# A change to a kernel

A Trainium2 kernel in raw Bass. Each change is traced through the code before it is run; then its result is given, and at the end why.

## The inputs

The reference program's inputs, by name, type and shape:

~~~text
x: float32 [6250, 128]
src: int32 [106250]
dst: int32 [106250]
edge_attr_128: float32 [106250, 128]
L0_gnn_phm_rule: float32 [4, 4, 4]
L0_gnn_W: float32 [4, 32, 32]
L0_gnn_bias: float32 [128]
L0_gnn_beta: float32 []
L1_gnn_W: float32 [128, 128]
L1_gnn_a: float32 [64]
~~~

## The kernel

This version passes the check below. Parts that the changes do not touch are left out, as marked.

~~~python
import concourse.bass as bass
from concourse import mybir
from contextlib import ExitStack
F32 = mybir.dt.float32
BF16 = mybir.dt.bfloat16
I32 = mybir.dt.int32
# ... lines 7 to 13 stand in the diff
                stage(s - lag, (s - lag) % unroll, (s - lag) // unroll)
    turns = (count - 1) // unroll
    first = -(-(max(lag for lag, _ in stages) + reach) // unroll)
    for s in range(first * unroll):
        static_step(s)
    with eng.Fori(first, turns) as i:
# ... lines 20 to 26 stand in the diff
        for lag, stage in stages:
            if 0 <= s - lag < count:
                stage(s - lag)
def apart(eng):
    eng.nop(nofuse=True)
def later(item, n):
    return not isinstance(item, int) or item >= n
def gnn_kernel(nc, x_in, src_in, dst_in, ea_in, rule_in, w0_in, bias_in, beta_in, w1_in, a_in, out):
    N, D = x_in.shape
    E = src_in.shape[0]
    PH = rule_in.shape[0]
    DB = D // PH
    HD = a_in.shape[0] // 2
    H = D // HD
    GB = 4
    GE = GB * P
    RING = 8
    NG = -(-E // (GE * RING)) * RING
    NB = NG * GB
    CT = -(-NB // P)
    FULL = E // P
    NT = -(-N // P)
    LAST = N - (NT - 1) * P
    NBAT = -(-NT // GB)
    TW = D + 2 * H
    IN_BANK = 3
# ... lines 53 to 55 left out
    WIN = GE
# ... lines 57 to 60 left out
    WGT = 4
    HRING = 4
    assert NT % GB == 1 and (NBAT - 1) % WXB == 0 and WGT == WXB and NG % RING == 0
    ctx = ExitStack()
    with ctx:
        def sb(name, shape, dt=F32):
            return ctx.enter_context(nc.sbuf_tensor(name, shape, dt))
        def sem(name):
            return ctx.enter_context(nc.semaphore(name))
        def sems(name, n):
            return [sem(f"{name}{i}") for i in range(n)]
# ... lines 72 to 75 left out
        ident = sb("ident", [P, P])
# ... lines 77 to 82 left out
        head_pick = sb("head_pick", [P, H])
# ... lines 84 to 96 left out
        a_heads = sb("a_heads", [P, 2 * H])
# ... lines 98 to 104 left out
        nodes = sb("nodes", [P, NT, D])
        hn = sb("hn", [P, 2, GB, D])
        hn_row = hn[:, :, :, :].rearrange("p u t d -> p u (t d)")
        hT = sb("hT", [P, 2, GE])
        stats = sb("stats", [P, NT, 6])
        mean_2 = sb("mean_2", [P, NT])
        spread_v = sb("spread_v", [P, NT])
        newton = sb("newton", [P, NT])
        norm = sb("norm", [P, 2, NT])
# ... lines 114 to 121 stand in the diff
        def over(buffer):
            flat = buffer[:, :, :] if len(buffer.shape) == 3 else buffer[:, :, :, :].rearrange("p a b c -> p a (b c)")
            return flat.rearrange("p a b -> p (a b)")[:, 0:CT * P].rearrange("p (t e) -> p t e", e=P)
        acc = sb("acc", [P, 2, N + WIN])
        msg = sb("msg", [P, RING, GB, TW])
        meta_g = sb("meta_g", [P, RING, 2 * GB], I32)
        flags = sb("flags", [P, 2, HALF * GE + 1], BF16)
        window = sb("window", [P, RING, GB, H])
# ... lines 130 to 132 left out
        drop = sb("drop", [P, RING])
        scale = sb("scale", [P, RING])
        carried = sb("carried", [P, 2])
        wgt = sb("wgt", [P, WGT, GB, D])
        prod = sb("prod", [P, 2, GB, D])
        onehot = sb("onehot", [P, RING, GB, P])
# ... lines 139 to 144 stand in the diff
        dst_i, prev_i, src_i = (over(b).bitcast(I32) for b in (pos, elu_e, fin))
        dst_f, src_f, start_f = (over(b) for b in (aggT, hT, seg_max))
        sums = ctx.enter_context(nc.psum_tensor("sums", [P, 2, 2, WIN], F32))
        row_psum = sums[:, 1, 0, :]
# ... lines 149 to 155 stand in the diff
        self_pool = sem("self_pool")
        pads_in = sem("pads_in")
        edges_in = sem("edges_in")
        weights_in = sem("weights_in")
        x_loaded = sems("x_loaded", LDX)
# ... lines 161 to 180 left out
        ln0_h = sems("ln0_h", WXB)
        ln0_part = sem("ln0_part")
        ln0_sum = sems("ln0_sum", WXB)
        h_stored = sems("h_stored", WXB)
# ... lines 185 to 190 left out
        mid_agg = sem("mid_agg")
        mid_out = sem("mid_out")
        mid_h = sem("mid_h")
        mid_hT_psum = sem("mid_hT_psum")
        mid_hT = sem("mid_hT")
        mid_wx_psum = sem("mid_wx_psum")
# ... lines 197 to 212 stand in the diff
                flagged=sems(f"flagged{k}_", 2),
                loaded=sems(f"loaded{k}_", (RING, 0)[k]),
                windowed=sems(f"windowed{k}_", (0, RING)[k]),
                gathered=sems(f"gathered{k}_", (HRING, RING)[k]),
# ... lines 217 to 224 left out
                weighed=sem(f"weighed{k}"),
                onehots=sem(f"onehots{k}"),
                onehotsT=sem(f"onehotsT{k}"),
                spread=sem(f"spread{k}"),
                targets=sem(f"targets{k}"),
                logits=sem(f"logits{k}"),
                multiplied=sem(f"multiplied{k}"),
                summed=sem(f"summed{k}"),
                merged=sem(f"merged{k}"),
                factored=sem(f"factored{k}"),
                acts=sem(f"acts{k}"),
            )
        L0, L1 = layer_sems(0), layer_sems(1)
        NE_DMA = 9
# ... lines 239 to 246 stand in the diff
            parts = (word % OFF, word // OFF % OFF, word // (OFF * OFF))
            return [0] + [nc.s_assert_within(eng.snap(x), 0, WIN - P, skip_runtime_bounds_check_because=
                                             "9 bits each, made by a min with WIN - P") for x in parts]
        @block.sync
        def _(sp):
# ... lines 252 to 254 left out
            for k in range(LDX - 1):
                sp.dma_start(nodes[:, k * step:(k + 1) * step, :],
# ... lines 257 to 259 left out
            sp.dma_start(nodes[0:LAST, NT - 1, :], x_in[(NT - 1) * P:N, :]).then_inc(x_loaded[LDX - 1], 16)
# ... lines 261 to 277 left out
            sp.dma_start(bias_all[:, :], bias_in.rearrange("(a d) -> a d", a=1).to_broadcast([P, D])).then_inc(weights_in, 16)
            sp.dma_start(beta[:, :], beta_in.rearrange("(a d) -> a d", a=1).to_broadcast([P, 1])).then_inc(weights_in, 16)
# ... lines 280 to 302 left out
            def store_h(b, u, use):
                sp.wait_ge(ln0_h[u], use + 1)
                if isinstance(b, int) and b == NBAT - 1:
                    sp.dma_start(h_dram[b * GE:N, :], wgt[0:LAST, u, 0, :]).then_inc(h_stored[u], 16)
                else:
                    sp.dma_start(h_dram[bass.ds(b * GE, GE), :].rearrange("(t p) d -> p t d", p=P),
                                 wgt[:, u, :, :]).then_inc(h_stored[u], 16)
            sweep(sp, NBAT, WXB, [(0, store_h)])
            def load_lists(g, s, use, k):
                half = slice(s, s + HALF)
                if later(g, RING):
                    sp.wait_ge(k["onehots"], g - (RING - HALF))
# ... lines 315 to 323 left out
                sp.dma_start(meta_g[:, half, :], meta[:, bass.ds(g, HALF), :]).then_inc(k["listed"][s // HALF], 16)
            def load_flags(g, s, k, rows):
                if later(g, RING):
                    sp.wait_ge(k["dropped"], g - (RING - HALF))
# ... lines 328 to 331 left out
            def load0(g, s, use):
                if s % HALF == 0:
                    load_lists(g, s, use, L0)
                if later(g, RING):
                    sp.wait_ge(L0["multiplied"], g - (RING - 1))
# ... lines 337 to 355 left out
            def store_wx(b, u, use):
                sp.wait_ge(mid_wx, b + 1)
                if isinstance(b, int) and b == NBAT - 1:
                    sp.dma_start(wx_dram[b * GE:N, :], msg[0:LAST, u, 0, :]).then_inc(wx_stored[u], 16)
                else:
                    sp.dma_start(wx_dram[bass.ds(b * GE, GE), :].rearrange("(t p) d -> p t d", p=P),
                                 msg[:, u, :, :]).then_inc(wx_stored[u], 16)
            sweep(sp, NBAT, WXB, [(0, store_wx)])
            sp.wait_ge(packed_ready, 1)
            def load1(g, s, use):
                if s % HALF == 0:
                    load_lists(g, s, use, L1)
                if isinstance(g, int) and g == 0:
                    for u in range(WXB):
                        sp.wait_ge(wx_stored[u], 16 * ((NBAT - 1 - u) // WXB + 1))
                if later(g, RING):
                    sp.wait_ge(L1["targets"], g - (RING - 1))
                first = sp.value_load(blk_row[0:1, 1, bass.ds(g * GB, 1)], min_val=0, max_val=N - 1)
                offset = offsets(sp, g)
                for b in range(GB):
                    sp.dma_start(window[:, s, b, :], wx_dram[bass.ds(first + offset[b], P), D + H:TW]).then_inc(L1["windowed"][s], 16)
            def flags1(g, s, use):
# ... lines 378 to 393 stand in the diff
            left = max(E - g * GE, 0)
            return (left >= P) + (left % P > 0)
        @block.gpsimd
        def _(pool):
# ... lines 398 to 400 left out
            pool.memset(ident[:, :], 0.0).then_inc(self_pool, 1)
# ... lines 402 to 404 left out
            pool.memset(head_pick[:, :], 0.0).then_inc(self_pool, 1)
            pool.wait_ge(self_pool, 5)
            pool.affine_select(out=ident[:, :], in_=ident[:, :], pattern=[[-1, P]], compare_op=ALU.not_equal,
# ... lines 408 to 412 left out
            pool.affine_select(out=head_pick[:, :], in_=head_pick[:, :], pattern=[[-HD, H]], compare_op=ALU.not_equal,
# ... lines 414 to 416 left out
            pool.affine_select(out=head_spread[:, :], in_=head_spread[:, :], pattern=[[1, D]], compare_op=ALU.is_ge,
                               fill=0.0, base=0, channel_multiplier=-HD).then_inc(self_pool, 1)
            pool.wait_ge(self_pool, 10)
            pool.affine_select(out=head_mask[:, :], in_=head_mask[:, :], pattern=[[HD, H]], compare_op=ALU.is_ge,
                               fill=0.0, base=HD - 1, channel_multiplier=-1).then_inc(self_pool, 1)
            pool.affine_select(out=head_spread[:, :], in_=head_spread[:, :], pattern=[[-1, D]], compare_op=ALU.is_ge,
                               fill=0.0, base=HD - 1, channel_multiplier=HD).then_inc(self_pool, 1)
# ... lines 424 to 431 left out
            def batch_numbers(b, u, done):
                n = 1 if isinstance(b, int) and b == NBAT - 1 else GB
                apart(pool)
                pool.tensor_copy(norm_b[:, u, :, 0:n], norm[:, :, bass.ds(b * GB, n)]).then_inc(done, 1)
# ... lines 436 to 439 left out
            def residual(b, u, use):
                if u not in DVE_SLOTS:
                    pool.wait_ge(ln0_h[u], use + 1)
                    apart(pool)
                    last = isinstance(b, int) and b == NBAT - 1
                    t = GB if not last else 1
                    tiles = nodes[:, bass.ds(b * GB, t), :] if not last else nodes[:, b * GB:b * GB + 1, :]
                    pool.tensor_tensor(tiles, tiles, wgt[:, u, 0:t, :], ALU.add).then_inc(ln0_sum[u], 1)
# ... lines 448 to 451 left out
            def gather0(g, s, use):
                pool.wait_ge(L0["listed"][s // HALF], 16 * (use + 1))
                if later(g, HRING):
                    pool.wait_ge(L0["lifted"], g - (HRING - 1))
                apart(pool)
                for b in range(GB):
                    pool.indirect_dma_start(hg[:, s % HRING, b, :], None, h_dram,
                                            bass.IndirectOffsetOnAxis(ap=meta_g[:, s, b:b + 1], axis=0)
                                            ).then_inc(L0["gathered"][s % HRING], 16)
            sweep_edges(pool, [(0, gather0)])
            def polish0(b):
                w = LAST if b == NBAT - 1 else GE
# ... lines 464 to 466 left out
                pool.tensor_tensor(diff[:, b % 2, 0:w], acc[:, 1, b * GE:b * GE + w], ring_h[:, b % HRING, 0:w], ALU.mult
                                   ).then_inc(mid_near, 1)
            straight(NBAT, [(0, polish0)])
            def gather1(g, s, use):
                pool.wait_ge(L1["listed"][s // HALF], 16 * (use + 1))
                if later(g, RING):
                    pool.wait_ge(L1["multiplied"], g - (RING - 1))
                apart(pool)
                for b in range(GB):
                    pool.indirect_dma_start(msg[:, s, b, :], None, wx_dram,
                                            bass.IndirectOffsetOnAxis(ap=meta_g[:, s, b:b + 1], axis=0)
                                            ).then_inc(L1["gathered"][s], 16)
# ... lines 479 to 492 stand in the diff
                if u not in DVE_SLOTS:
                    act.wait_ge(ln0_numbers, b + 1)
                    if later(b, WXB):
                        act.wait_ge(h_stored[u], 16 * use)
                        act.wait_ge(ln0_sum[u], use)
                    apart(act)
                    for t in range(1 if isinstance(b, int) and b == NBAT - 1 else GB):
                        ins = act.activation(wgt[:, u, t, :], nodes[:, bass.ds(b * GB + t, 1), :].rearrange("p a d -> p (a d)"),
                                             ACT.Relu, bias=norm_b[:, u, 1, t:t + 1], scale=norm_b[:, u, 0, t:t + 1])
                    ins.then_inc(ln0_h[u], 1)
            act.wait_ge(const_ready, 1)
            meta_t = meta[:, :, :].rearrange("p (t g) k -> p t g k", t=CT)
            for t in range(CT):
                act.wait_ge(table_T, 2 * t + 1)
                act.activation(meta_t[:, t, :, 0:GB], bank[2][:, 0:P].rearrange("p (g b) -> p g b", b=GB), ACT.Copy
                               ).then_inc(table_out, 1)
                act.wait_ge(table_T, 2 * t + 2)
# ... lines 510 to 524 stand in the diff
                apart(act)
                act.activation(carried[:, :], acc[:, :, bass.ds(node, 1)].rearrange("p k a -> p (k a)"), ACT.Copy,
# ... lines 527 to 537 stand in the diff
            for u in range(WXB):
                if u not in DVE_SLOTS:
                    act.wait_ge(ln0_sum[u], (NBAT - 1 - u) // WXB + 1)
            def weigh0(g, s, use):
                act.wait_ge(L0["unturned"], g + 1)
                if later(g, WGT):
                    act.wait_ge(L0["summed"], g - (WGT - 1))
                act.activation(wgt[:, s % WGT, :, :], bank[2][:, :].rearrange("p (b d) -> p b d", b=GB), ACT.Exp)
                if later(g, 1):
                    act.wait_ge(L0["multiplied"], g)
                act.activation(wgt_psum, bank[2][:, :], ACT.Exp).then_inc(L0["weighed"], 1)
                act.wait_ge(L0["dropped"], g + 1)
                act.activation(scale[:, s:s + 1], drop[:, s:s + 1], ACT.Exp).then_inc(L0["factored"], 1)
            def merge0(g, s, use):
                merge(g, s, use, L0, None)
            def lift0(g, s, use):
                turn = 2 * use + (s >= HRING)
                act.wait_ge(L0["gathered"][s % HRING], 64 * (turn + 1))
                if later(g, 1):
                    act.wait_ge(L0["added"], g)
                act.activation(row_psum, ring_h[:, s % HRING, :], ACT.Copy).then_inc(L0["lifted"], 1)
            sweep_edges(act, [(5, merge0), (0, lift0), (3, weigh0)])
            act.wait_ge(L0["merged"], NG)
            def seed0(b):
                w = LAST if b == NBAT - 1 else GE
                if b >= HRING:
                    act.wait_ge(mid_out, b - HRING + 1)
                near = ring_h[:, b % HRING, 0:w]
                act.activation(near, acc[:, 1, b * GE:b * GE + w], ACT.Ln).then_inc(mid_log, 1)
                act.wait_ge(mid_log, b + 1)
                act.activation(bank[b % HRING][:, 0:w], near, ACT.Exp, scale=-1.0)
                act.activation(near, near, ACT.Exp, scale=-1.0).then_inc(mid_seed, 1)
            straight(NBAT, [(0, seed0)])
            act.wait_ge(normed, 2)
            def h1(b):
                if b >= 2:
                    act.wait_ge(mid_hT_psum, b - 1)
                for t in range(1 if b == NBAT - 1 else GB):
                    n = b * GB + t
                    ins = act.activation(hn[:, b % 2, t, :], nodes[:, n, :], ACT.Relu,
                                         bias=norm[:, 1, n:n + 1], scale=norm[:, 0, n:n + 1])
                ins.then_inc(mid_h, 1)
            straight(NBAT, [(0, h1)])
            def weigh1(g, s, use):
# ... lines 582 to 584 left out
                act.activation(head_wgt, logit_d[:, s % 2, :], ACT.Exp).then_inc(L1["headed"], 1)
                if later(g, WGT):
                    act.wait_ge(L1["summed"], g - (WGT - 1))
                act.activation(wgt[:, s % WGT, :, :].rearrange("p b (h d) -> p (b h) d", h=H),
                               logit_d[:, s % 2, :].rearrange("p (k a) -> p k a", a=1).to_broadcast([P, GB * H, HD]),
                               ACT.Exp).then_inc(L1["weighed"], 1)
                act.activation(scale[:, s:s + 1], bank[3][:, 64 + s:65 + s], ACT.Exp).then_inc(L1["factored"], 1)
            def spread1(g, s, use):
                act.wait_ge(L1["onehotsT"], g + 1)
# ... lines 594 to 619 stand in the diff
            links = [0]
            def link(ins):
                links[0] += 1
                ins.then_inc(setup_dve, 1)
                dve.wait_ge(setup_dve, links[0])
            def statistics(b):
                apart(dve)
                for t in range(1 if isinstance(b, int) and b == NBAT - 1 else GB):
                    ins = dve.bn_stats(stats[:, bass.ds(b * GB + t, 1), :].rearrange("p a k -> p (a k)"),
                                       nodes[:, bass.ds(b * GB + t, 1), :].rearrange("p a d -> p (a d)"))
                ins.then_inc(measured, 1)
            def norm_all_nodes():
# ... lines 632 to 634 left out
                link(dve.tensor_tensor(v, stats[:, :, 2], stats[:, :, 5], ALU.add))
                link(dve.scalar_tensor_tensor(v, v, 1.0 / D, y, ALU.mult, ALU.add))
                link(dve.tensor_tensor(mean_2[:, :], stats[:, :, 1], stats[:, :, 4], ALU.add))
                link(dve.tensor_scalar(v, v, EPS, None, ALU.add))
                link(dve.tensor_scalar(t.bitcast(I32), v.bitcast(I32), 1, None, ALU.logical_shift_right))
                link(dve.tensor_scalar(y.bitcast(I32), t.bitcast(I32), -1, 0x5F3759DF, ALU.mult, ALU.add))
# ... lines 641 to 675 left out
            def h0(b, u, use):
                if u in DVE_SLOTS:
# ... lines 678 to 684 left out
                    for t in range(GB):
                        ins = dve.tensor_scalar(run_max[:, 0, t * D:(t + 1) * D],
                                                nodes[:, bass.ds(b * GB + t, 1), :].rearrange("p a d -> p (a d)"),
                                                norm_b[:, u, 0, t:t + 1], norm_b[:, u, 1, t:t + 1], ALU.mult, ALU.add)
                    ins.then_inc(ln0_part, 1)
                    dve.wait_ge(ln0_part, 3 * made + 1)
                    lnx = run_max[:, 0, :].rearrange("p (t d) -> p t d", d=D)
                    dve.tensor_scalar(wgt[:, u, :, :], lnx, 0.0, None, ALU.max).then_inc(ln0_h[u], 1)
                    tiles = nodes[:, bass.ds(b * GB, GB), :]
                    dve.scalar_tensor_tensor(tiles, lnx, 0.0, tiles, ALU.max, ALU.add).then_inc(ln0_part, 2)
# ... lines 695 to 709 left out
            dve.tensor_scalar(beta_ident[:, :], ident[:, :], beta[:, 0:1], None, ALU.mult).then_inc(beta_ready, 1)
            for j in range(2):
                ins = dve.tensor_scalar(a_heads[:, j * H:(j + 1) * H], head_mask[:, :], a_col[:, j:j + 1], None, ALU.mult)
            ins.then_inc(a_made, 1)
            dve.wait_ge(aug_psum, 1)
            dve.tensor_copy(w1_aug[:, 0:D], bank[0][:, 0:D])
            dve.tensor_copy(w1_aug[:, D:TW], bank[0][:, D:TW]).then_inc(aug_ready, 1)
            def one_hot(g, s, use, k):
                if later(g, RING):
                    dve.wait_ge(k["summed"], g - (RING - 1))
                dve.wait_ge(k["listed"][s // HALF], 16 * (use + 1))
                key = meta_g[:, s, GB:2 * GB].bitcast(F32)
                for b in range(GB):
                    ins = dve.tensor_scalar(onehot[:, s, b, :], iota_f[:, :], key[:, b:b + 1], None, ALU.is_equal)
                ins.then_inc(k["onehots"], 1)
            def segment_max(g, s, use, k, n, data):
                par = s % 2
                run = run_max[0:n, par, :] if k is L0 else head_run
                run_end = run_max[0:n, 1 - par, GE - 1:GE] if k is L0 else seg_max[0:n, 1 - par, GE - 1:GE]
                lo = s % HALF * GE
                flag = flags[0:n, s // HALF, lo:lo + GE + 1]
                dve.wait_ge(k["flagged"][s // HALF], 16 * (use + 1))
                if isinstance(g, int) and g == 0:
                    before = -BIG
                else:
                    dve.wait_ge(k["dropped"], g)
                    before = run_end
                dve.tensor_tensor_scan(run, flag[:, 0:GE], data, before, ALU.add, ALU.max
                                       ).then_inc(k["scanned"], 1)
                dve.wait_ge(k["scanned"], 2 * g + 1)
                dve.tensor_tensor_scan(seg_max[0:n, par, ::-1], flag[:, GE:0:-1], run[:, ::-1], -BIG,
                                       ALU.add, ALU.max).then_inc(k["scanned"], 1)
                dve.wait_ge(k["scanned"], 2 * g + 2)
                if not (isinstance(g, int) and g == 0):
                    if later(g, RING):
                        dve.wait_ge(k["factored"], g - (RING - 1))
                    dve.scalar_tensor_tensor(drop[0:n, s:s + 1], run_end, seg_max[0:n, par, 0:1],
                                             flag[:, 0:1], ALU.subtract, ALU.add).then_inc(k["dropped"], 1)
                else:
                    dve.memset(drop[0:n, s:s + 1], 0.0).then_inc(k["dropped"], 1)
# ... lines 750 to 758 left out
            def maxima0(g, s, use):
                par = s % 2
# ... lines 761 to 766 left out
            def products0(g, s, use):
                if later(g, 2):
                    dve.wait_ge(L0["summed"], g - 1)
                dve.wait_ge(L0["weighed"], g + 1)
                dve.tensor_tensor(prod[:, s % 2, :, :], wgt_psum.rearrange("p (b d) -> p b d", b=GB), msg[:, s, :, 0:D],
                                  ALU.mult).then_inc(L0["multiplied"], 1)
            def one_hot0(g, s, use):
                if later(g, RING):
                    dve.wait_ge(L0["summed"], g - (RING - 1))
# ... lines 776 to 778 left out
                dve.tensor_tensor(onehot[:, s, :, :], steps, key, ALU.is_equal).then_inc(L0["onehots"], 1)
# ... lines 780 to 783 left out
            def part_of_bias(ins):
                parts[0] += 1
                ins.then_inc(bias_step, 1)
# ... lines 787 to 797 left out
            dve.wait_ge(L0["merged"], NG)
            def divide0(b):
# ... lines 800 to 804 left out
                dve.scalar_tensor_tensor(ring_h[:, b % HRING, 0:w], near, -1.0, acc[:, 0, b * GE:b * GE + w],
                                         ALU.mult, ALU.mult).then_inc(mid_agg, 1)
            def finish0(b):
                last = b == NBAT - 1
# ... lines 809 to 811 left out
                tiles = nodes[0:rows, b * GB:b * GB + t, :]
# ... lines 813 to 822 left out
            def hT1(b, u, use):
# ... lines 824 to 826 left out
                w = P if isinstance(b, int) and b == NBAT - 1 else GE
                dve.tensor_copy(hT[:, u % 2, 0:w], bank[u % 2][:, 0:w]).then_inc(mid_hT, 1)
            def wx1(b, u, use):
# ... lines 830 to 832 left out
                if not (isinstance(b, int) and b == NBAT - 1):
                    dve.tensor_copy(msg[:, u, IN_BANK, :], sums[:, u % 2, 1, 0:TW])
                t = 1 if isinstance(b, int) and b == NBAT - 1 else IN_BANK
                dve.tensor_copy(msg[:, u, 0:t, :], bank[2 + u % 2][:, 0:t * TW].rearrange("p (t d) -> p t d", d=TW)
                                ).then_inc(mid_wx, 1)
            sweep(dve, NBAT, WXB, [(1, hT1), (3, wx1)])
            def one_hot1(g, s, use):
                one_hot(g, s, use, L1)
            def logits1(g, s, use):
                dve.wait_ge(L1["gathered"][s], 64 * (use + 1))
                dve.wait_ge(L1["targets"], g + 1)
# ... lines 844 to 857 stand in the diff
                    dve.wait_ge(L1["weighed"], g - 1)
                dve.tensor_tensor(logit_d[:, s % 2, :], logit[:, s % WGT, :], bank[3][:, 0:GB * H], ALU.subtract
                                  ).then_inc(L1["shifted"], 1)
            def products1(g, s, use):
                if later(g, 2):
                    dve.wait_ge(L1["summed"], g - 1)
                dve.wait_ge(L1["headed"], g + 1)
                head = head_wgt.rearrange("p (b h a) -> p b h a", h=H, a=1).to_broadcast([P, GB, H, HD])
# ... lines 866 to 906 stand in the diff
            pe.wait_ge(dst_rows, 1)
            pe.matmul(bank[0][:, 0:CT], group_pick[:, :], dst_f[:, :, 0], start=True, stop=True).then_inc(base_found, 1)
            pe.wait_ge(src_rows, 1)
            pe.wait_ge(key_rows, 1)
            for t in range(CT):
                if t:
                    pe.wait_ge(table_out, 2 * t - 1)
                pe.transpose(bank[2][:, 0:P], src_f[:, t, :], ident[:, :]).then_inc(table_T, 1)
                if t:
                    pe.wait_ge(table_out, 2 * t)
                pe.transpose(bank[3][:, 0:P], dst_f[:, t, :], ident[:, :]).then_inc(table_T, 1)
            pe.wait_ge(weights_in, 16 * W_DMA)
            pe.wait_ge(a_made, 1)
            pe.transpose(bank[0][:, 0:D], w1[:, :], ident[:, :])
            pe.matmul(bank[0][:, D:TW], w1[:, :], a_heads[:, :], start=True, stop=True).then_inc(aug_psum, 1)
            pe.wait_ge(aug_ready, 1)
            pe.wait_ge(packed_ready, 1)
# ... lines 924 to 940 stand in the diff
                pe.wait_ge(L0["added"], g + 1)
                if later(g, 2):
                    pe.wait_ge(L0["shifted"], g - 1)
                for b in range(GB):
                    ins = pe.matmul(bank[s % 2][:, b * P:(b + 1) * P], msg[:, s, b, 0:D], beta_ident[:, :],
                                    start=True, stop=True)
                ins.then_inc(L0["msgT"], 1)
            def unturn0(g, s, use):
                pe.wait_ge(L0["shifted"], g + 1)
                if later(g, 1):
                    pe.wait_ge(L0["weighed"], g)
                for b in range(GB):
                    ins = pe.transpose(bank[2][:, b * P:(b + 1) * P], diff[:, s % 2, b * P:(b + 1) * P], ident[:, :])
                ins.then_inc(L0["unturned"], 1)
            def sums0(g, s, use):
                segment_sums(g, s, L0)
            pe.wait_ge(beta_ready, 1)
            sweep_edges(pe, [(4, sums0), (0, turn0), (2, unturn0)])
            pe.wait_ge(phm_ready, 1)
            pe.wait_ge(bias_made, 1)
            def layer_out(b):
                last = b == NBAT - 1
# ... lines 963 to 965 left out
                elif b == 0:
                    pe.wait_ge(L0["merged"], NG)
                pe.matmul(sums[0:rows, b % 2, 0, 0:t * D], ones_parts[:, 0:rows],
                          bias_parts[:, 0:t, :].rearrange("p t d -> p (t d)"), start=True, stop=False, skip_group_check=True)
                pe.wait_ge(mid_agg, b + 1)
                for i in range(t):
                    ins = pe.matmul(sums[0:rows, b % 2, 0, i * D:(i + 1) * D],
                                    ring_h[:, b % HRING, i * P:i * P + rows], phm[:, :, :].rearrange("p j b -> p (j b)"),
                                    start=False, stop=(i == t - 1), skip_group_check=True)
                ins.then_inc(mid_out, 1)
            straight(NBAT, [(0, layer_out)])
            def turn_h(b, u, use):
# ... lines 978 to 980 left out
                for t in range(1 if isinstance(b, int) and b == NBAT - 1 else GB):
                    ins = pe.transpose(bank[u][:, t * P:(t + 1) * P], hn[:, u, t, :], ident[:, :])
                ins.then_inc(mid_hT_psum, 1)
            def layer_in(b, u, use):
# ... lines 985 to 987 left out
                elif isinstance(b, int) and b == 0:
                    pe.wait_ge(self_res, NBAT)
                for t in range(1 if isinstance(b, int) and b == NBAT - 1 else GB):
                    where = sums[:, u, 1, 0:TW] if t == IN_BANK else bank[2 + u][:, t * TW:(t + 1) * TW]
                    ins = pe.matmul(where, hT[:, u, t * P:(t + 1) * P], w1_aug[:, :], start=True, stop=True)
                ins.then_inc(mid_wx_psum, 1)
            sweep(pe, NBAT, 2, [(1, turn_h), (2, layer_in)])
            pe.wait_ge(mid_wx, NBAT)
            def onehotT1(g, s, use):
                pe.wait_ge(L1["onehots"], g + 1)
                if later(g, 1):
                    pe.wait_ge(L1["spread"], g)
                for b in range(GB):
                    ins = pe.transpose(bank[0][:, b * P:(b + 1) * P], onehot[:, s, b, :], ident[:, :])
                ins.then_inc(L1["onehotsT"], 1)
            def targets1(g, s, use):
                pe.wait_ge(L1["spread"], g + 1)
                pe.wait_ge(L1["windowed"][s], 16 * GB * (use + 1))
# ... lines 1006 to 1012 stand in the diff
                pe.wait_ge(L1["logits"], 2 * g + 2)
# ... lines 1014 to 1020 stand in the diff
                if later(g, 1):
                    pe.wait_ge(L1["shifted"], g)
                if later(g, 1):
                    pe.wait_ge(L1["factored"], g)
                pe.matmul(bank[3][:, 64 + s:65 + s], head_spread[:, :], drop[0:H, s:s + 1], start=True, stop=True)
# ... lines 1026 to 1047 stand in the diff
    import numpy as _np
    import concourse.bacc as _bacc
    from concourse.bass_utils import run_bass_kernel_spmd as _run
# ... lines 1051 to 1063 left out
~~~

## The check

Each version is built for the chip and then run in the instruction-level simulator with its race detector on. The run must end, and the outputs must be finite and agree with the reference within bounds. A version can fail by a data race, a semaphore race, a deadlock, NaN or inf, wrong values, a read of memory that it has not written, or a refusal by the build. The simulator fills memory that was never written with NaN and refuses most reads of bytes that still belong to an earlier tile. The race detector takes semaphore waits and drains, with what follows from them, as order. Queue order serves between TensorE's matmuls and transposes, except in the row-tile case below; on another engine it does not order a compute instruction's write after an earlier compute instruction's read, whatever the distance. It also counts as data races, when nothing orders them, two engines on one PSUM bank and 32-partition quadrant, reads included; two matmuls from different row tiles of one tiling mode into one bank and quadrant; and two Pool instructions in which different Q7 cores both read or both write the same 16 partitions, the cores being counted from each operand's start partition. A wait on an engine's compute instruction covers its earlier compute instructions. Most reads of SBUF or PSUM bytes last written under another tensor's name are refused, padding included.

## Change 1, to the kernel above

~~~diff
--- before.py
+++ after.py
@@ -7,7 +7,7 @@
 ALU = mybir.AluOpType
 ACT = mybir.ActivationFunctionType
 P = 128
-def sweep(eng, count, unroll, stages, reach=2):
+def sweep(eng, count, unroll, stages, reach=2, until=None):
     def static_step(s):
         for lag, stage in stages:
             if 0 <= s - lag < count:
@@ -20,7 +20,7 @@
         for u in range(unroll):
             for lag, stage in stages:
                 stage(i * unroll + (u - lag), (u - lag) % unroll, i if u >= lag else i - 1)
-    for s in range(turns * unroll, count + max(lag for lag, _ in stages)):
+    for s in range(turns * unroll, until or count + max(lag for lag, _ in stages)):
         static_step(s)
 def straight(count, stages):
     for s in range(count + max(lag for lag, _ in stages)):
@@ -114,8 +114,9 @@
         norm_b = sb("norm_b", [P, WXB, 2, GB])
         ring_h = sb("ring_h", [P, HRING, GE])
         hg = ring_h[:, :, :].rearrange("p r (b d) -> p r b d", d=D)
-        inv_head = sb("inv_head", [P, GB * H])
+        inv_head = sb("inv_head", [P, 2, GB * H])
         aggT = ring_h[:, 2:4, :]
+        FIN = 4
         pos = sb("pos", [P, 2, GE])
         elu_e = sb("elu_e", [P, 2, GE])
         fin = sb("fin", [P, 2, GE])
@@ -139,6 +140,8 @@
         onehotT = sb("onehotT", [P, 2, GE])
         bias_hi, bias_mid, bias_lo = (hn[:, 0, i, :].bitcast(BF16)[:, 0:D] for i in range(3))
         bias_rest = hn[:, 1, 0, :]
+        res = onehot[:, 0:FIN, :, :].rearrange("p s b d -> p s (b d)")
+        above = wgt[:, :, :, :].rearrange("p s b d -> p s (b d)")
         logit_v = sb("logit_v", [P, GB * H])
         logit = sb("logit", [P, WGT, GB * H])
         logit_d = sb("logit_d", [P, 2, GB * H])
@@ -149,7 +152,9 @@
         wgt_psum = sums[:, 1, 1, :]
         head_wgt = sums[:, 1, 0, 0:GB * H]
         head_run = sums[0:H, 1, 1, :]
-        bank = [ctx.enter_context(nc.psum_tensor(f"bank{i}", [P, GE], F32)) for i in range(4)]
+        banks = ctx.enter_context(nc.psum_tensor("banks", [P, 4, GE], F32))
+        bank = [banks[:, i, :] for i in range(4)]
+        own_sums, spare_sums = sums[:, 0, :, :], banks[:, 0:2, :]
         iota_psum = bank[3][:, 0:P]
         LDX = 5
         const_ready = sem("const_ready")
@@ -197,16 +202,16 @@
         mid_wx = sem("mid_wx")
         wx_stored = sems("wx_stored", WXB)
         pads_stored = sem("pads_stored")
-        fin_num = sem("fin_num")
-        fin_den = sem("fin_den")
         fin_psum = sem("fin_psum")
         fin_inv = sem("fin_inv")
         fin_y = sem("fin_y")
         fin_neg = sem("fin_neg")
         fin_exp = sem("fin_exp")
         fin_pos = sem("fin_pos")
+        fin_above = sem("fin_above")
+        fin_sum = sem("fin_sum")
         fin_out = sem("fin_out")
-        out_stored = sems("out_stored", 2)
+        out_stored = sems("out_stored", 4)
         def layer_sems(k):
             return dict(
                 listed=sems(f"listed{k}_", 2),
@@ -239,8 +244,13 @@
         W_DMA = 3 + 2 * PH + H
         self_res = sem("self_res")
         packed_ready = sem("packed_ready")
-        def sweep_edges(eng, stages):
-            sweep(eng, NG, RING, stages, reach=RING)
+        def sweep_edges(eng, stages, until=None):
+            sweep(eng, NG, RING, stages, reach=RING, until=until)
+        def extent(b):
+            return (1, LAST) if b == NBAT - 1 else (GB, P)
+        def last(stage, back, **where):
+            g = NG - 1 - back
+            stage(g, g % RING, g // RING, **where)
         block = ctx.enter_context(nc.Block())
         def offsets(eng, g):
             word = eng.value_load(packed[0:1, bass.ds(g, 1)], min_val=0, max_val=(WIN - P) * (1 + OFF + OFF * OFF))
@@ -378,16 +388,17 @@
                 if s % HALF == 0:
                     load_flags(g, s, L1, H)
             sweep_edges(sp, [(0, load1), (2, flags1)])
-            def store_out(b, u, use):
+            def store_out(b):
+                t, r = extent(b)
                 sp.wait_ge(fin_out, b + 1)
-                if isinstance(b, int) and b == NBAT - 1:
-                    sp.dma_start(out[b * GE:N, :], fin[0:LAST, u, 0:D]).then_inc(out_stored[u], 16)
+                if t == 1:
+                    sp.dma_start(out[b * GE:N, :], res[0:r, b % FIN, 0:D]).then_inc(out_stored[b % FIN], 16)
                 else:
-                    sp.dma_start(out[bass.ds(b * GE, GE), :].rearrange("(t p) d -> p t d", p=P),
-                                 fin[:, u, :].rearrange("p (t d) -> p t d", d=D)).then_inc(out_stored[u], 16)
-            sweep(sp, NBAT, 2, [(0, store_out)])
-            for u in range(2):
-                sp.wait_ge(out_stored[u], 16 * ((NBAT + 1 - u) // 2))
+                    sp.dma_start(out[b * GE:(b + 1) * GE, :].rearrange("(t p) d -> p t d", p=P),
+                                 res[:, b % FIN, :].rearrange("p (t d) -> p t d", d=D)).then_inc(out_stored[b % FIN], 16)
+            straight(NBAT, [(0, store_out)])
+            for u in range(FIN):
+                sp.wait_ge(out_stored[u], 16 * ((NBAT - 1 - u) // FIN + 1))
         def loads0(g):
             if (g + 1) * GE <= E:
                 return 1
@@ -479,14 +490,12 @@
             for u in range(WXB):
                 pool.wait_ge(wx_stored[u], 16 * ((NBAT - 1 - u) // WXB + 1))
             sweep_edges(pool, [(0, gather1)])
-            def denominators(b, u, use):
-                if later(b, 2):
-                    pool.wait_ge(fin_psum, b - 1)
-                apart(pool)
-                w = LAST if isinstance(b, int) and b == NBAT - 1 else GE
-                pool.tensor_copy(hT[:, u, 0:w], acc[:, 1, bass.ds(b * GE, w)]).then_inc(fin_den, 1)
-            pool.wait_ge(L1["merged"], NG)
-            sweep(pool, NBAT, 2, [(0, denominators)])
+            def residual_sum(b):
+                if b % 2:
+                    pool.wait_ge(fin_above, b // 2 + 1)
+                    tiles = above[:, b % FIN, :].rearrange("p (t d) -> p t d", d=D)
+                    pool.tensor_tensor(tiles, tiles, nodes[:, b * GB:(b + 1) * GB, :], ALU.add).then_inc(fin_sum, 1)
+            straight(NBAT, [(0, residual_sum)])
         @block.scalar
         def _(act):
             def h0(b, u, use):
@@ -510,15 +519,14 @@
                 act.activation(meta_t[:, t, :, GB:2 * GB].bitcast(F32), bank[3][:, 0:P].rearrange("p (g b) -> p g b", b=GB),
                                ACT.Copy).then_inc(table_out, 1)
             sweep(act, NBAT, WXB, [(0, h0)])
-            def merge(g, s, use, k, read_out):
-                par = 0
+            def merge(g, s, use, k, read_out, where=own_sums):
                 if not (isinstance(g, int) and g == 0):
                     node = act.value_load(blk_row[0:1, 1, bass.ds(g * GB, 1)], min_val=0, max_val=N - 1)
                 act.wait_ge(k["summed"], g + 1)
                 if isinstance(g, int) and g == 0:
                     if read_out is not None:
                         act.wait_ge(read_out, NBAT)
-                    act.activation(acc[:, :, 0:WIN], sums[:, par, :, :], ACT.Copy).then_inc(k["merged"], 1)
+                    act.activation(acc[:, :, 0:WIN], where, ACT.Copy).then_inc(k["merged"], 1)
                     return
                 act.wait_ge(k["factored"], g + 1)
                 act.wait_ge(k["merged"], g)
@@ -527,11 +535,11 @@
                                scale=scale[:, s:s + 1]).then_inc(k["acts"], 1)
                 act.wait_ge(k["acts"], g)
                 apart(act)
-                act.activation(acc[:, 0, bass.ds(node, 1)], sums[:, par, 0, 0:1], ACT.Identity,
+                act.activation(acc[:, 0, bass.ds(node, 1)], where[:, 0, 0:1], ACT.Identity,
                                bias=carried[:, 0:1])
-                act.activation(acc[:, 1, bass.ds(node, 1)], sums[:, par, 1, 0:1], ACT.Identity,
+                act.activation(acc[:, 1, bass.ds(node, 1)], where[:, 1, 0:1], ACT.Identity,
                                bias=carried[:, 1:2])
-                act.activation(acc[:, :, bass.ds(node + 1, WIN - 1)], sums[:, par, :, 1:WIN], ACT.Copy
+                act.activation(acc[:, :, bass.ds(node + 1, WIN - 1)], where[:, :, 1:WIN], ACT.Copy
                                ).then_inc(k["merged"], 1)
             act.wait_ge(weights_in, 16 * W_DMA)
             act.wait_ge(blk_loaded, 16)
@@ -594,26 +602,30 @@
                 if later(g, 2):
                     act.wait_ge(L1["targets"], g - 1)
                 act.activation(onehotT[:, s % 2, :], bank[0][:, :], ACT.Copy).then_inc(L1["spread"], 1)
-            def merge1(g, s, use):
-                merge(g, s, use, L1, mid_agg)
-            sweep_edges(act, [(5, weigh1), (1, spread1), (7, merge1)])
-            def elu(b, u, use):
+            def merge1(g, s, use, where=own_sums):
+                merge(g, s, use, L1, mid_agg, where)
+            sweep_edges(act, [(5, weigh1), (1, spread1), (7, merge1)], until=NG + 2)
+            last(weigh1, 2)
+            last(merge1, 4)
+            last(weigh1, 1)
+            last(merge1, 3, where=spare_sums)
+            last(merge1, 2)
+            last(weigh1, 0)
+            last(merge1, 1, where=spare_sums)
+            last(merge1, 0)
+            def elu(b):
+                t, r = extent(b)
+                y = ring_h[0:r, b % HRING, 0:t * D]
+                below = bank[b % HRING][0:r, 0:t * D]
                 act.wait_ge(fin_y, b + 1)
-                if later(b, 2):
-                    act.wait_ge(fin_out, b - 1)
-                w = D if isinstance(b, int) and b == NBAT - 1 else GE
-                r = LAST if isinstance(b, int) and b == NBAT - 1 else P
-                act.activation(elu_e[0:r, u, 0:w], aggT[0:r, u, 0:w], ACT.Relu, scale=-1.0).then_inc(fin_neg, 1)
+                if b % 2:
+                    if b >= FIN:
+                        act.wait_ge(fin_out, b - FIN + 1)
+                    act.activation(above[0:r, b % FIN, 0:t * D], y, ACT.Relu).then_inc(fin_above, 1)
+                act.activation(below, y, ACT.Relu, scale=-1.0).then_inc(fin_neg, 1)
                 act.wait_ge(fin_neg, b + 1)
-                act.activation(elu_e[0:r, u, 0:w], elu_e[0:r, u, 0:w], ACT.Exp, scale=-1.0).then_inc(fin_exp, 1)
-            def numerators(b, u, use):
-                if later(b, 2):
-                    act.wait_ge(fin_psum, b - 1)
-                apart(act)
-                w = LAST if isinstance(b, int) and b == NBAT - 1 else GE
-                act.activation(hn_row[:, u, 0:w], acc[:, 0, bass.ds(b * GE, w)], ACT.Copy).then_inc(fin_num, 1)
-            act.wait_ge(L1["merged"], NG)
-            sweep(act, NBAT, 2, [(2, elu), (0, numerators)])
+                act.activation(below, below, ACT.Exp, scale=-1.0).then_inc(fin_exp, 1)
+            straight(NBAT, [(0, elu)])
         @block.vector
         def _(dve):
             dve.memset(nodes[:, NT - 1, :], 0.0).then_inc(node_pad, 1)
@@ -844,14 +856,14 @@
                 if later(g, 1):
                     dve.wait_ge(L1["logits"], 2 * g)
                 dve.tensor_tensor(logit_v[:, :].rearrange("p (b h) -> p b h", h=H),
-                                  bank[2][:, 0:GB * H].rearrange("p (b h) -> p b h", h=H),
+                                  bank[1][:, 0:GB * H].rearrange("p (b h) -> p b h", h=H),
                                   msg[:, s, :, D:D + H], ALU.add).then_inc(L1["logits"], 1)
                 dve.wait_ge(L1["logits"], 2 * g + 1)
                 dve.scalar_tensor_tensor(logit[:, s % WGT, :], logit_v[:, :], 0.2, logit_v[:, :], ALU.mult, ALU.max
                                          ).then_inc(L1["logits"], 1)
             def maxima1(g, s, use):
                 dve.wait_ge(L1["msgT"], g + 1)
-                segment_max(g, s, use, L1, H, bank[1][0:H, :])
+                segment_max(g, s, use, L1, H, bank[2][0:H, :])
             def shift1(g, s, use):
                 dve.wait_ge(L1["unturned"], g + 1)
                 if later(g, 2):
@@ -866,41 +878,51 @@
                 dve.tensor_tensor(prod[:, s % 2, :, :].rearrange("p b (h d) -> p b h d", h=H), head,
                                   msg[:, s, :, 0:D].rearrange("p b (h d) -> p b h d", h=H), ALU.mult
                                   ).then_inc(L1["multiplied"], 1)
-            sweep_edges(dve, [(6, products1), (3, logits1), (5, shift1), (4, maxima1), (0, one_hot1)])
-            def divide(b, u, use):
-                last = isinstance(b, int) and b == NBAT - 1
-                t = 1 if last else GB
-                w, r = t * D, (LAST if last else P)
+            sweep_edges(dve, [(6, products1), (3, logits1), (5, shift1), (4, maxima1), (0, one_hot1)], until=NG + 2)
+            last(products1, 3)
+            last(shift1, 2)
+            last(maxima1, 1)
+            last(logits1, 0)
+            last(products1, 2)
+            last(shift1, 1)
+            last(maxima1, 0)
+            last(products1, 1)
+            last(shift1, 0)
+            last(products1, 0)
+            def divide(b):
+                t, r = extent(b)
+                inv = inv_head[0:r, b % 2, 0:t * H]
+                y = ring_h[0:r, b % HRING, 0:t * D]
+                den = sums[0:r, b % 2, b // 2 % 2, 0:t * D].rearrange("p (k d) -> p k d", d=HD)[:, :, 0:1]
                 dve.wait_ge(fin_psum, b + 1)
-                if later(b, 1):
-                    dve.wait_ge(fin_y, b)
-                dve.reciprocal(inv_head[0:r, 0:t * H], bank[2 + u][0:r, 0:t * H]).then_inc(fin_inv, 1)
-                if later(b, 2):
-                    dve.wait_ge(fin_exp, b - 1)
-                    dve.wait_ge(fin_pos, b - 1)
+                dve.reciprocal(inv.rearrange("p (k a) -> p k a", a=1), den).then_inc(fin_inv, 1)
+                if b >= HRING:
+                    dve.wait_ge(fin_exp, b - HRING + 1)
+                    dve.wait_ge(fin_pos, (b - HRING) // 2 + 1)
                 dve.wait_ge(fin_inv, b + 1)
-                dve.tensor_tensor(aggT[0:r, u, 0:w].rearrange("p (k d) -> p k d", d=HD),
-                                  bank[u][0:r, 0:w].rearrange("p (k d) -> p k d", d=HD),
-                                  inv_head[0:r, 0:t * H].rearrange("p (k a) -> p k a", a=1).to_broadcast([r, t * H, HD]),
+                dve.tensor_tensor(y.rearrange("p (k d) -> p k d", d=HD),
+                                  bank[b % HRING][0:r, 0:t * D].rearrange("p (k d) -> p k d", d=HD),
+                                  inv.rearrange("p (k a) -> p k a", a=1).to_broadcast([r, t * H, HD]),
                                   ALU.mult).then_inc(fin_y, 1)
-            def finish1(b, u, use):
-                last = isinstance(b, int) and b == NBAT - 1
-                t = 1 if last else GB
-                w, r = t * D, (LAST if last else P)
-                tiles = nodes[:, b * GB:b * GB + 1, :] if last else nodes[:, bass.ds(b * GB, GB), :]
-                if later(b, 2):
-                    dve.wait_ge(fin_out, b - 1)
-                dve.wait_ge(fin_y, b + 1)
-                dve.scalar_tensor_tensor(pos[0:r, u, 0:w].rearrange("p (t d) -> p t d", d=D),
-                                         aggT[0:r, u, 0:w].rearrange("p (t d) -> p t d", d=D), 0.0, tiles[0:r],
-                                         ALU.max, ALU.add).then_inc(fin_pos, 1)
-                dve.wait_ge(fin_pos, b + 1)
+                if b % 2 == 0:
+                    if b >= FIN:
+                        dve.wait_ge(fin_out, b - FIN + 1)
+                    dve.wait_ge(fin_y, b + 1)
+                    dve.scalar_tensor_tensor(above[0:r, b % FIN, 0:t * D].rearrange("p (t d) -> p t d", d=D),
+                                             y.rearrange("p (t d) -> p t d", d=D), 0.0,
+                                             nodes[0:r, b * GB:b * GB + t, :], ALU.max, ALU.add).then_inc(fin_pos, 1)
+            def finish1(b):
+                t, r = extent(b)
+                if b % 2:
+                    dve.wait_ge(fin_sum, b // 2 + 1)
+                else:
+                    dve.wait_ge(fin_pos, b // 2 + 1)
                 dve.wait_ge(fin_exp, b + 1)
-                if later(b, 2):
-                    dve.wait_ge(out_stored[u], 16 * use)
-                dve.scalar_tensor_tensor(fin[0:r, u, 0:w], elu_e[0:r, u, 0:w], -1.0, pos[0:r, u, 0:w], ALU.add, ALU.add
-                                         ).then_inc(fin_out, 1)
-            sweep(dve, NBAT, 2, [(1, divide), (2, finish1)])
+                if b >= FIN:
+                    dve.wait_ge(out_stored[b % FIN], 16 * (b // FIN))
+                dve.scalar_tensor_tensor(res[0:r, b % FIN, 0:t * D], bank[b % HRING][0:r, 0:t * D], -1.0,
+                                         above[0:r, b % FIN, 0:t * D], ALU.add, ALU.add).then_inc(fin_out, 1)
+            straight(NBAT, [(0, divide), (2, finish1)])
         @block.tensor
         def _(pe):
             pe.wait_ge(const_ready, 1)
@@ -924,17 +946,17 @@
             for par in range(1):
                 for j in range(2):
                     ins = pe.matmul(sums[:, par, j, :], zero_row[0:1, 0:P], zero_row[0:1, :], start=True, stop=True)
-            def segment_sums(g, s, k):
+            def segment_sums(g, s, k, where=own_sums, free=0):
                 par = s % 2
                 offset = offsets(pe, g)
                 pe.wait_ge(k["onehots"], g + 1)
                 pe.wait_ge(k["multiplied"], g + 1)
                 if later(g, 1):
-                    pe.wait_ge(k["merged"], g)
+                    pe.wait_ge(k["merged"], g - free)
                 for b in range(GB):
                     off = offset[b]
                     for j, (what, slot) in enumerate(((prod, par), (wgt, s % WGT))):
-                        ins = pe.matmul(sums[:, 0, j, bass.ds(off, P)], what[:, slot, b, :], onehot[:, s, b, :],
+                        ins = pe.matmul(where[:, j, bass.ds(off, P)], what[:, slot, b, :], onehot[:, s, b, :],
                                         start=(b == 0), stop=(b == GB - 1), skip_group_check=True)
                 ins.then_inc(k["summed"], 1)
             def turn0(g, s, use):
@@ -1006,7 +1028,7 @@
                 if later(g, 1):
                     pe.wait_ge(L1["logits"], 2 * g - 1)
                 for b in range(GB):
-                    ins = pe.matmul(bank[2][:, b * H:(b + 1) * H], onehotT[:, s % 2, b * P:(b + 1) * P], window[:, s, b, :],
+                    ins = pe.matmul(bank[1][:, b * H:(b + 1) * H], onehotT[:, s % 2, b * P:(b + 1) * P], window[:, s, b, :],
                                     start=True, stop=True)
                 ins.then_inc(L1["targets"], 1)
             def turn1(g, s, use):
@@ -1014,7 +1036,7 @@
                 if later(g, 1):
                     pe.wait_ge(L1["scanned"], 2 * g - 1)
                 for b in range(GB):
-                    ins = pe.transpose(bank[1][0:H, b * P:(b + 1) * P], logit[:, s % WGT, b * H:(b + 1) * H], ident[:, :])
+                    ins = pe.transpose(bank[2][0:H, b * P:(b + 1) * P], logit[:, s % WGT, b * H:(b + 1) * H], ident[:, :])
                 ins.then_inc(L1["msgT"], 1)
             def unturn1(g, s, use):
                 pe.wait_ge(L1["dropped"], g + 1)
@@ -1026,22 +1048,31 @@
                 for b in range(GB):
                     ins = pe.transpose(bank[3][:, b * H:(b + 1) * H], seg_max[0:H, s % 2, b * P:(b + 1) * P], ident[0:H, 0:H])
                 ins.then_inc(L1["unturned"], 1)
-            def sums1(g, s, use):
-                segment_sums(g, s, L1)
-            sweep_edges(pe, [(4, turn1), (1, onehotT1), (7, sums1), (2, targets1), (4, unturn1)])
-            def turn_out(b, u, use):
-                last = isinstance(b, int) and b == NBAT - 1
-                pe.wait_ge(fin_num, b + 1)
-                pe.wait_ge(fin_den, b + 1)
-                if later(b, 2):
-                    pe.wait_ge(fin_y, b - 1)
-                r = LAST if last else P
-                for t in range(1 if last else GB):
-                    pe.transpose(bank[u][0:r, t * D:(t + 1) * D], hn_row[:, u, t * P:t * P + r], ident[:, :])
-                    ins = pe.matmul(bank[2 + u][0:r, t * H:(t + 1) * H], hT[:, u, t * P:t * P + r], head_pick[:, :],
-                                    start=True, stop=True)
+            def sums1(g, s, use, where=own_sums, free=0):
+                segment_sums(g, s, L1, where, free)
+            sweep_edges(pe, [(4, turn1), (1, onehotT1), (7, sums1), (2, targets1), (4, unturn1)], until=NG + 2)
+            last(turn1, 1)
+            last(sums1, 4)
+            last(unturn1, 1)
+            last(turn1, 0)
+            pe.wait_ge(L1["spread"], NG)
+            pe.wait_ge(L1["logits"], 2 * NG)
+            last(sums1, 3, where=spare_sums, free=1)
+            last(sums1, 2, free=1)
+            last(unturn1, 0)
+            last(sums1, 1, where=spare_sums, free=1)
+            last(sums1, 0, free=1)
+            def turn_out(b):
+                t, r = extent(b)
+                if b >= HRING:
+                    pe.wait_ge(fin_out, b - HRING + 1)
+                for i in range(t):
+                    at = b * GE + i * P
+                    pe.transpose(sums[0:r, b % 2, b // 2 % 2, i * D:(i + 1) * D], acc[:, 1, at:at + r], ident[:, :])
+                    ins = pe.transpose(bank[b % HRING][0:r, i * D:(i + 1) * D], acc[:, 0, at:at + r], ident[:, :])
                 ins.then_inc(fin_psum, 1)
-            sweep(pe, NBAT, 2, [(1, turn_out)])
+            pe.wait_ge(L1["merged"], NG)
+            straight(NBAT, [(0, turn_out)])
 _INS = ["x", "src", "dst", "edge_attr_128", "L0_gnn_phm_rule", "L0_gnn_W", "L0_gnn_bias", "L0_gnn_beta",
         "L1_gnn_W", "L1_gnn_a"]
 def kernel(**inputs):
~~~

### Trace

1. The hunks in order.
 - `sweep` gains `until`, which cuts the tail.
 - `inv_head` becomes [P,2,32]-like; `FIN = 4`.
 - `res` aliases `onehot` slots 0-3; `above` aliases `wgt`.
 - Four PSUM tensors `bank0..3` become one `banks`; `spare_sums = banks[:, 0:2, :]`.
 - `fin_num`/`fin_den` go; `fin_above`, `fin_sum` come; `out_stored` has 4.
 - `last(stage, back)` is added; `store_out` is static and reads `res`.
 - Pool: `denominators` becomes `residual_sum` on odd b.
 - ACT: `merge` takes `where`; the tail is reordered; `elu` writes `bank` in PSUM.
 - DVE: the tail is reordered; `logits1` reads bank 1, `maxima1` bank 2; `divide`/`finish1` are rewritten.
 - PE: `segment_sums` takes `where, free`; targets go to bank 1, `msgT` to bank 2; `turn_out` transposes `acc` directly.

2. Tail coverage. `until=NG+2` ends each sweep after step s = NG+1. On ACT, weigh1 (lag 5) reaches g = NG-4, merge1 (lag 7) NG-6, spread1 NG. The explicit tail has weigh1 back 2, 1, 0 = NG-3, NG-2, NG-1 and merge1 back 4..0 = NG-5..NG-1. Step s=NG+1 gives weigh1 g=NG-4 and merge1 g=NG-6, so both meet exactly. DVE: products1 (6) reaches NG-5, then back 3..0 = NG-4..NG-1; shift1 (5) reaches NG-4, then NG-3..NG-1; maxima1 (4) reaches NG-3, then NG-2, NG-1; logits1 (3) reaches NG-2, then NG-1. PE: sums1 reaches NG-6, then NG-5..NG-1; turn1 (4) and unturn1 (4) reach NG-3, then NG-2, NG-1; targets1 (2) reaches NG-1. All complete.

3. Does the reordering deadlock? Take N1 = NG-1. PE order after the sweep: turn1(NG-2), sums1(NG-5), unturn1(NG-2), turn1(NG-1), waits, sums1(NG-4), sums1(NG-3), unturn1(NG-1), sums1(NG-2), sums1(NG-1).
 - turn1(NG-2) waits `logits` 2(NG-2)+2, from DVE logits1(NG-2) in the sweep, and `scanned` 2(NG-2)-1, maxima1(NG-3), in the sweep. DVE's sweep needs PE's unturn1(NG-4) for shift1(NG-4) and products1(NG-5) needs `headed` of weigh1(NG-5); all earlier.
 - sums1(NG-5) needs products1(NG-5), the DVE sweep's last step, and `merged` NG-5, meaning merge1(NG-6), the ACT sweep's last.
 - unturn1(NG-2) needs `dropped` NG-1: DVE maxima1(NG-2), preceded by products1(NG-4) and shift1(NG-3). Products1(NG-4) needs weigh1(NG-4) in the ACT sweep and `summed` >= NG-5, sums1(NG-6). Shift1(NG-3) needs unturn1(NG-3), sweep. It closes.
 - unturn1 also waits `shifted` g = NG-2 (shift1(NG-3)) and `factored` NG-2, meaning weigh1(NG-3). ACT's weigh1(NG-3) is first in its tail, needs `shifted` NG-2 and `summed` g-3 = NG-6. Closes.

4. Later waits. turn1(NG-1) needs `logits` 2NG: DVE logits1(NG-1), after maxima1(NG-2); its `scanned` wait is 2NG-3, met inside maxima1(NG-2). `spread` NG comes from the sweep. DVE logits1(NG-1) needs `targets` NG, met. Next DVE products1(NG-3) needs `headed` NG-2, weigh1(NG-3), and `summed` >= NG-4, that is sums1(NG-5), already issued. shift1(NG-2): unturn1(NG-2). maxima1(NG-1): `msgT` NG, turn1(NG-1), issued before the spare sums. products1(NG-2): `headed` NG-1 from weigh1(NG-2), `summed` NG-3, sums1(NG-4). ACT order: weigh1(NG-3), merge1(NG-5), weigh1(NG-2), merge1(NG-4). weigh1(NG-2) needs `shifted` NG-1 and `summed` g-3 = NG-5; fine. merge1(NG-4) waits `factored` NG-3 and sums1(NG-4).

5. PE sums1(NG-4), free=1, waits `merged` NG-5; `multiplied` NG-3 from products1(NG-4). sums1(NG-3) waits `merged` NG-4, merge1(NG-5), so the own bank is free. unturn1(NG-1) waits `dropped` NG (maxima1(NG-1)), `shifted` NG-1, `factored` NG-1 (weigh1(NG-2)). sums1(NG-2) waits `merged` NG-3 (merge1(NG-4)), the spare's previous reader, and `multiplied` NG-1. ACT: merge1(NG-3), then weigh1(NG-1), needing `shifted` NG: DVE order products1(NG-2), shift1(NG-1); of the sums, products1(NG-2) waited on sums1(NG-4) only. weigh1(NG-1) waits `summed` NG-4. merge1(NG-2) follows sums1(NG-2). sums1(NG-1) waits `merged` NG-2, products1(NG-1) waits `summed` NG-2 (sums1(NG-3)). No cycle.

6. Which bank does weigh1 produce its `head_wgt` in? `sums[:,1,0]`; `logit_d` parity: shift1(NG-1) waits (behind `if later(g, 2)`, line 857) `weighed` NG-2, weigh1(NG-3). Fine. `head_wgt` is one buffer: weigh1(g) needs products1(g-1); the wait lies in lines 582-584, left out. For weigh1(NG-1) this would be `multiplied` NG-1, products1(NG-2), preceding shift1(NG-1) on DVE, so even its `shifted` wait covers it. For weigh1(NG-2), products1(NG-3) precedes shift1(NG-2). For weigh1(NG-3), products1(NG-4) precedes shift1(NG-3). All covered.

7. Spare banks 0 and 1. Last users: bank 0 by onehotT1, read by spread1(NG-1): `wait_ge(L1["spread"], NG)`. Bank 1 now holds targets, read by logits1's first op, `logits` 2NG-1; the wait is 2NG. msgT moved to bank 2 (DVE scan reads it), so it does not meet bank 1. Does bank 1 or 2 collide in the main loop? targets1(g) waits `logits` 2g-1, the read of bank 1 at g-1. turn1(g) waits `scanned` 2g-1, the first scan of g-1, which alone reads bank 2. First users: hT1's and wx1's reads, closed by `pe.wait_ge(mid_wx, NBAT)` before layer 1.

8. Unwritten PSUM in the spare. Windows: matmuls write `where[:, j, ds(off, P)]` with off at most WIN-P, while merge reads all 512 columns of `where`. For `own_sums` a zero matmul wrote everything first. In the spare, banks 0 and 1 hold old data: onehotT in bank 0 and, in bank 1, targets in 32-odd columns plus hT leftovers. Does that spoil values? Start=True on b == 0 only clears bits; columns not written retain old data, and merge1 copies all: `acc[:, :, node+1 .. node+WIN-1] <- where[:, :, 1:WIN]`. In own_sums the same stale data from earlier groups is copied as well, past the group's last node.

9. Are such stale columns overwritten later? Merge g+1 writes from its own node over WIN columns, and each node above g's last is either g+1's first node or later. Columns beyond the last touched node are garbage until the next merge; g+1's window starts at the node where g ends, or beyond, and covers 512. Gaps within a group's window (nodes not hit by any edge) are written if inside the 128-wide tiles; gaps between tiles would be garbage for own_sums too. After the final group, g = NG-1, own_sums is used. Its window tail holds stale own_sums data; if NG-1's node window ends past N, `acc` has N + WIN columns. The passing code depends on full coverage likewise.

10. Does start matter across matmuls? With b=0 start clears the bank's bits; b>0 overwrites where the bit is clear and adds where set. In the spare, b=0's start=True clears bits in the whole bank, so the stale data is not added to. Padding groups: edges past E have key values unseen; sums1 still writes the 128 columns at offsets. A group in the spare copies stale data to columns that its tiles do not write, where own_sums would copy earlier sums; either is garbage at nodes already merged only if the node goes backward. Node comes from `blk_row`, monotonic by the sorted list.

11. Final phase PSUM. turn_out waits `merged` NG. It writes `sums[0:r, b%2, b//2%2]` and `bank[b%4]`. Sums[.,1,0] is `head_wgt`, last read by products1(NG-1), before sums1(NG-1): covered. Sums[.,1,1] is `head_run`, read by scans: covered via `dropped`. Bank 2's last scan and bank 3's reads (shift1, weigh1 factor) precede merged NG. Bank 0/1: merge1(NG-2) precedes. For b >= 4, `fin_out` b-3 = finish1(b-4), after divide read both and ACT's Exp wrote `bank`.

12. `elu` writes bank[b%4] after `fin_y` b+1, divide's second op having read it; `den` read earlier through `fin_inv`. PE on b+1 uses another bank. finish1(b) waits `fin_exp` b+1. Relu then Exp in place is separated by `fin_neg`. Partial batch rows 0:r match.

13. `above` = wgt, WGT = 4: last PE reader sums1(NG-1), before `merged`. `res` = onehot slots 0-3: same; SP and the DVE finish follow `fin_psum`. A read under another name: `res` and `above` are views of the same tensors. `ring_h` y slots: `fin_exp` b-3 covers both ACT reads, including `above` Relu earlier; `fin_pos` (b-4)//2+1 covers even-b reads: b=4 needs 1, b=5 needs 1, b=6 needs 2. ring_h earlier users are layer_out, long done. `inv_head[b%2]`: reciprocal(b) overwrites what divide(b-2)'s multiply read. On DVE queue order does not serve. finish1(b-2) runs in step b after divide(b); its waits are later. Does divide(b) wait on `fin_y` b-1? For even b-2, divide(b-2) itself waits `fin_y` b-1 before `fin_pos`. For odd b (b-2 odd), divide(b-1), even, waits `fin_y` b, above b-1. Closed both ways.

14. `above` slot b%4 write for b>=4 waits `fin_out` b-3. On DVE even b: finish1(b-4) was issued in step b-2; fine. ACT odd: likewise. Pool `residual_sum` waits `fin_above` b//2+1; odd b only. If NBAT-1 is odd, Pool would take a whole 4-tile slice with a partial batch; `(NBAT - 1) % WXB == 0` makes NBAT-1 even when WXB is even, and WXB == WGT == 4. So the last b is even. finish1 odd: `fin_sum` b//2+1, b=1 needs 1. Even: `fin_pos` b//2+1.

15. `res` store: `out_stored[b%4]` 16*(b//4), reuse matched; end count (NBAT-1-u)//4+1 matches. Operands: finish1 reads one PSUM input and one SBUF; divide's multiply one PSUM and one SBUF. Transposes from `acc[:, 1, at:at+r]` give r rows by P columns, D = P as D*GB = GE implies; last columns end at N. Pool touches only SBUF. `merge` with `where[:, :, ...]` over `banks` spans two contiguous banks, as `sums` did.

16. Does Pool's residual_sum conflict with nodes readers? `nodes` is read by DVE for even b and was finalised in layer 0; visibility follows `fin_above` through the chain from wx1 and `self_res`. `fin_out` is shared by PE and SP; one producer.

17. Weighing: no fault survives. The riskiest access is the spare window, banks 0 and 1, closed by `pe.wait_ge(L1["spread"], NG)` and `pe.wait_ge(L1["logits"], 2 * NG)`; what remains open is whether every spare column was written under the new single name, which holds for hT turns (banks 0 and 1 fully) and onehotT. Forecast: it passes.

Verdict before the run: it passes the check (chance of passing: 77 in 100).

### Result

The version failed with a data race.

~~~text
RaceCondition: Single-core race (core 0)
READ(wgt) without proper synchronization with prior op WRITE(wgt) which is Activation instruction #3440, but this READ is only synchronized with Activation instructions through #3439.
Prior Instruction I-6786 : ACT Activation wait:S[summed1]>=204 out=[dt.float32@wgt_set+1536:[[2048, 128], [1, 512]]] in=[dt.float32@logit_d_set+16:[[32, 128], [1, 16], [0, 32]], 0, 1, 0] func=ActivationFunctionType.Exp  update:S[weighed1]++1
Current Instruction I-14893 :  PE Matmult out=[dt.float32@sums_set+512:[[2048, 128], [1, 128]]] in=[dt.float32@onehot_set+3584:[[4096, 128], [1, 128]], dt.float32@wgt_set+1536:[[2048, 128], [1, 128]]] start_tensor_calc=True stop_tensor_calc=False tile_size=(128, 128) tile_position=(0, 0) 
~~~

## Trying a fix

The PE matmul reads `wgt` slot 3 (+1536) and `onehot` slot 7 (+3584). The ACT write waits `summed1` >= 204, so g-3 = 204 and g = 207, which by both slots fits NG-1. `weigh1` writes `head_wgt` first (`headed`) and `wgt` second (`weighed`). `products1` waits only `headed`, so `multiplied` NG leaves PE one ACT instruction short: #3439, not #3440. Formerly `merged` g came from merge1(g-1), behind weigh1(g) on ACT. With `free=1`, sums1(NG-1) waits `merged` NG-2, from merge1(NG-3), which the new ACT tail puts before weigh1(NG-1). `last(sums1, 0, free=1)` therefore needs `weighed` NG. For sums1(NG-4), sums1(NG-3) and sums1(NG-2), the awaited merge still follows their own weigh1, so one wait at this call is enough and the early bank release stays.

~~~diff
--- before.py
+++ after.py
@@ -1062,4 +1062,5 @@
             last(unturn1, 0)
             last(sums1, 1, where=spare_sums, free=1)
+            pe.wait_ge(L1["weighed"], NG)
             last(sums1, 0, free=1)
             def turn_out(b):
~~~

`weighed` reaches NG only with the `wgt` write of weigh1(NG-1), so the matmul is ordered after it. That write needs shift1(NG-1), fed by unturn1(NG-1), and `summed` NG-4; PE has issued both before the new wait, so no cycle arises. NG is the final count and ACT its only producer. The remaining risk is a second fault in the rewritten final phase, unseen behind this one; the printed waits there close on a recount. Chance of passing: 86 in 100.

The patched version passed the check.

The run confirms that the order carried by the `weighed` increment was what the last `sums1` lacked. The other three `free=1` calls passed without such a wait, as the count of their `merged` waits foretold. The argument that no cycle arises rests in part on left-out lines 582 to 584, where the trace and the fix place the wait of `weigh1` for `shifted`; the passing run shows only that no deadlock occurred. The patched version was not run on a chip. The patch cures the fault. It gives up only the chance for the last `sums1` to start before its own weights are written, and keeps the tail order and `free=1`. Having `products1` wait for `weighed` instead of `headed` would also serve, with more order.

## Why change 1 failed

The rule is the check's: a wait covers an instruction and its earlier ones, not its later ones, so an increment from the first of two activations says nothing of the second.

Before the change, `pe.wait_ge(k["merged"], g)` protected the read of `wgt` besides freeing the output bank, through ACT's issue order alone.

The Trainium skill's architecture page calls unsynchronised access between engines a real hazard. DVE's product takes time in which the write may land; whether a chip would read stale weights was not tested.

The trace in hindsight. Step 5 went wrong. It says "sums1(NG-1) waits `merged` NG-2" and ends "No cycle", treating `merged` only as freedom of the output bank. It never asked what that wait had also ordered. Steps 4 and 5 had both needed facts: `products1` waits on `headed`, and ACT runs `merge1(NG-3)`, "then weigh1(NG-1)". The printed `weigh1` puts the `wgt` write after the `headed` increment.

Step 13 checked `wgt` merely as a slot to be reused as `above`. Step 1's "[P,2,32]-like" and step 8's "32-odd columns" are wrong too: GB*H is 16, by the message's `[1, 16]`. Step 2's "spread1 NG" is one too far: the last group is NG-1. Step 17 named the spare window as riskiest, which the message does not concern, and its "no fault survives" did not hold; the patched version needed one more wait.

To carry over. When a wait's count is loosened to free a buffer earlier, list every operand of the waiting instruction and recheck which of them that count covered through the producer engine's issue order, especially where the tail order is rewritten by hand.
